# A change to a kernel

A Trainium2 kernel in Tile. Each change is traced through the code before it is run; then its result is given, and at the end why.

## The reference

~~~python
import numpy as np
import jax
import jax.numpy as jnp
def _softmax(x, axis=-1):
    return jax.nn.softmax(x, axis=axis)
def _gelu(x):
    return jax.nn.gelu(x, approximate=True)
def _silu(x):
    return jax.nn.silu(x)
def _sigmoid(x):
    return jax.nn.sigmoid(x)
def _layernorm(x, axis=-1, eps=1e-05):
    m = jnp.mean(x, axis=axis, keepdims=True)
    v = jnp.var(x, axis=axis, keepdims=True)
    return (x - m) / jnp.sqrt(v + eps)
def _scatter_add(tgt, idx, src, axis=0):
    return tgt.at[idx].add(src)
def _segment_sum(src, seg, n):
    return jax.ops.segment_sum(src, seg, n)
kernel_name = 'mk_gnn_preln_d1_gnn_r8_ca77dd'
def setup_inputs(seed: int=0):
    np.random.seed(seed)
    _w = jnp.asarray
    def _rec_inputs():
        import jax
        import jax.numpy as jnp
        _gk = jax.random.key(seed)
        x = -0.000202 + 1 * jax.random.normal(jax.random.fold_in(_gk, 1), (6250, 128), jnp.float32)
        src = jax.random.randint(jax.random.fold_in(_gk, 2), (200000,), 0, 6250, jnp.int32)
        dst = jnp.minimum((6250 * jax.random.uniform(jax.random.fold_in(_gk, 3), (200000,)) ** 2.0).astype(jnp.int32), 49999)
        _o = jnp.argsort(dst, stable=True)
        src = src[_o]
        dst = dst[_o]
        edge_attr_20 = jax.random.uniform(jax.random.fold_in(_gk, 11), (200000, 20), jnp.float32, 0.0, 1)
        edge_weight1 = jax.random.uniform(jax.random.fold_in(_gk, 13), (200000, 1), jnp.float32, 0.0, 1)
        return (x, src, dst, edge_attr_20, edge_weight1)
    x, src, dst, edge_attr_20, edge_weight1 = _rec_inputs()
    def _L0_gnn_setup():
        import jax, jax.numpy as jnp
        import numpy as np
        N_ATOMS = 6250
        N_PAIRS = 200000
        F = 128
        NF = 128
        RBF = 20
        LOG2 = float(np.log(2.0))
        def shifted_softplus(x):
            return jax.nn.softplus(x) - LOG2
        key = jax.random.key(seed)
        ks = jax.random.split(key, 12)
        inv = lambda n: 1.0 / np.sqrt(n)
        return {'atomic_embedding': jax.random.normal(ks[0], (N_ATOMS, F), jnp.float32), 'pair_indices': jax.random.randint(ks[1], (2, N_PAIRS), 0, N_ATOMS, jnp.int32), 'f_ij': jax.random.uniform(ks[2], (N_PAIRS, RBF), jnp.float32), 'f_ij_cutoff': jax.random.uniform(ks[3], (N_PAIRS, 1), jnp.float32), 'W_in': jax.random.normal(ks[4], (F, NF), jnp.float32) * inv(F), 'W_f1': jax.random.normal(ks[5], (RBF, NF), jnp.float32) * inv(RBF), 'b_f1': jnp.zeros((NF,), jnp.float32), 'W_f2': jax.random.normal(ks[6], (NF, NF), jnp.float32) * inv(NF), 'b_f2': jnp.zeros((NF,), jnp.float32), 'W_o1': jax.random.normal(ks[7], (NF, F), jnp.float32) * inv(NF), 'b_o1': jnp.zeros((F,), jnp.float32), 'W_o2': jax.random.normal(ks[8], (F, F), jnp.float32) * inv(F), 'b_o2': jnp.zeros((F,), jnp.float32)}
    _L0_gnn_all = _L0_gnn_setup()
    _L0_gnn_in = {k: v for k, v in _L0_gnn_all.items() if k in ('W_in', 'W_f1', 'b_f1', 'W_f2', 'b_f2', 'W_o1', 'b_o1', 'W_o2', 'b_o2')}
    del _L0_gnn_all
    return {'x': x, 'src': src, 'dst': dst, 'edge_attr_20': edge_attr_20, 'edge_weight1': edge_weight1, 'L0_gnn_W_in': _L0_gnn_in['W_in'], 'L0_gnn_W_f1': _L0_gnn_in['W_f1'], 'L0_gnn_b_f1': _L0_gnn_in['b_f1'], 'L0_gnn_W_f2': _L0_gnn_in['W_f2'], 'L0_gnn_b_f2': _L0_gnn_in['b_f2'], 'L0_gnn_W_o1': _L0_gnn_in['W_o1'], 'L0_gnn_b_o1': _L0_gnn_in['b_o1'], 'L0_gnn_W_o2': _L0_gnn_in['W_o2'], 'L0_gnn_b_o2': _L0_gnn_in['b_o2']}
def reference(x, src, dst, edge_attr_20, edge_weight1, L0_gnn_W_in, L0_gnn_W_f1, L0_gnn_b_f1, L0_gnn_W_f2, L0_gnn_b_f2, L0_gnn_W_o1, L0_gnn_b_o1, L0_gnn_W_o2, L0_gnn_b_o2):
    import jax
    import jax.numpy as jnp
    def _L0_gnn_ref(atomic_embedding, pair_indices, f_ij, f_ij_cutoff, W_in, W_f1, b_f1, W_f2, b_f2, W_o1, b_o1, W_o2, b_o2):
        import jax, jax.numpy as jnp
        import numpy as np
        N_ATOMS = 6250
        N_PAIRS = 200000
        F = 128
        NF = 128
        RBF = 20
        LOG2 = float(np.log(2.0))
        def shifted_softplus(x):
            return jax.nn.softplus(x) - LOG2
        idx_i = pair_indices[0]
        idx_j = pair_indices[1]
        x = atomic_embedding @ W_in
        W_ij = shifted_softplus(f_ij @ W_f1 + b_f1) @ W_f2 + b_f2
        W_ij = W_ij * f_ij_cutoff
        x_ij = x[idx_j] * W_ij
        out = jax.ops.segment_sum(x_ij, idx_i, num_segments=N_ATOMS)
        return shifted_softplus(out @ W_o1 + b_o1) @ W_o2 + b_o2
    edge_index = jnp.stack([src, dst])
    h = jnp.maximum(_layernorm(x, axis=-1), 0.0)
    x = x + _L0_gnn_ref(h, edge_index, edge_attr_20, edge_weight1, L0_gnn_W_in, L0_gnn_W_f1, L0_gnn_b_f1, L0_gnn_W_f2, L0_gnn_b_f2, L0_gnn_W_o1, L0_gnn_b_o1, L0_gnn_W_o2, L0_gnn_b_o2)
    return x
_drawn_inputs = setup_inputs
def setup_inputs(seed=0):
    import zlib
    import numpy as np
    out = dict(_drawn_inputs(seed))
    spreads = {'L0_gnn_b_f1': (0.0, 0.1),
     'L0_gnn_b_f2': (0.0, 0.1),
     'L0_gnn_b_o1': (0.0, 0.1),
     'L0_gnn_b_o2': (0.0, 0.1)}
    factors = {}
    for name, (base, spread) in spreads.items():
        noise = np.random.default_rng([zlib.crc32(name.encode()), seed]).standard_normal(out[name].shape)
        drawn = base * np.exp(spread * noise) if base else spread * noise
        out[name] = jnp.asarray(drawn.astype(out[name].dtype))
    for name, factor in factors.items():
        out[name] = (out[name] * factor).astype(out[name].dtype)
    return out
~~~

## The kernel

This version passes the check below. Parts that the changes do not touch are left out, as marked.

~~~python
from contextlib import ExitStack
import concourse.bass as bass
import concourse.tile as tile
from concourse import mybir
from concourse._compat import with_exitstack
F32 = mybir.dt.float32
BF16 = mybir.dt.bfloat16
I32 = mybir.dt.int32
I16 = mybir.dt.int16
F16 = mybir.dt.float16
AF = mybir.ActivationFunctionType
ALU = mybir.AluOpType
AX = mybir.AxisListType
PSUM = bass.MemoryType.PSUM
DRAM = bass.MemoryType.DRAM
SP = mybir.EngineType.SP
EPS = 1e-5
P = 128
SC = 1024
SEG = 512
GRP = 16
# ... lines 22 to 34 stand in the diff
LCAP = 7
PW = 387
MW = 388
PREP_GAP = 9
TAIL_AHEAD = 5
WIN = 21
WSEG = 256
HB = 64
NR = 3 * WIN
NACC = 4
FPARTS = ((0, 3), (3, 2), (5, 1))
CQ = 16
EARLY_N = 256
ZMAX = 60.0
@with_exitstack
def tile_gnn(ctx: ExitStack, tc: tile.TileContext, x, fB, cT, srcT, srcr, dstr, win_, wf1, wf2, bias, bo1c, wo1,
             wo2, consts, ident, cmap, out, n_edges):
    nc = tc.nc
    N = out.shape[0]
    NP = x.shape[0]
    NB, RB, BE = fB.shape
    EP = NB * BE
    KF = 6 * RB
    K1 = KF + 3
    FE = RB * BE // P
    NSC = EP // SC
    HALF = NSC // 2
    spread = big(NSC)
    NCH = -(-n_edges // P)
    NQ = -(-NCH // 4)
    NPT = NP // P
    groups = node_groups(NP)
    tgroups = [(g * 512, min(4, (NP - g * 512) // P)) for g in range(-(-NP // 512))]
    NG = len(groups)
    caps = base_caps(NP, NSC)
    ACC_R = NP + P
    GN = NP // GRP
# ... lines 72 to 78 stand in the diff
    splain = [q for q in range(NQ) if q not in mpi]
    plain = {q: n for n, q in enumerate(splain)}
    NS = len(splain)
    LB, LE = listed(NS) if spread else (0, 0)
    CE = min(128, EP // P) if spread else EP // P
    CB = min(4 * NS + 64, EP // P) if spread else 0
    lend = splain[LE - 1] if LE else 0
    scat = [0] * (NQ + 60)
    for q in splain:
        scat[q + (2 if LB <= plain[q] < LE else 4)] += min(4, NCH - 4 * q)
    NW = (LE - LB) // SW
    LR = P * NW
    wend = [splain[LB + SW * (w + 1) - 1] for w in range(NW)]
    for w in range(NW):
        scat[wend[w] + 16] += 1
    for q in mpq[1::2] + mpq[-1:] * (len(mpq) % 2):
        scat[q + 10] += 1
    RET = max(120, sum(scat) - 64)
    ret_at = min(i for i in range(len(scat)) if sum(scat[:i + 1]) >= RET)
    cp = ctx.enter_context(tc.tile_pool(name="cp", bufs=1))
    dp = ctx.enter_context(tc.tile_pool(name="dp", bufs=1, space=DRAM))
    edge = ctx.enter_context(ExitStack())
    ld = edge.enter_context(tc.tile_pool(name="ld", bufs=3))
    wk = edge.enter_context(tc.tile_pool(name="wk", bufs=2))
    sp_ = edge.enter_context(tc.tile_pool(name="sp", bufs=4))
    ps = edge.enter_context(tc.tile_pool(name="ps", bufs=2, space=PSUM))
    accs = []
    for k in range(NACC):
        a_ = dp.tile([ACC_R + LR, P], F32, name=f"acc{k}")
        accs.append(a_)
    tab = dp.tile([NP * 3, P], BF16, name="tab")
# ... lines 110 to 130 left out
    wo2_sb = cp.tile([P, P], F32, name="wo2_sb")
    accT = cp.tile([P, NP], F32, name="accT")
    zero = accT[:, :ACC_R // ZR]
    wgtb = cp.tile([P, 1], BF16, name="wgtb")
    iotw = cp.tile([P, GN // 2 + SLOTS], F16, name="iot")
    iot = iotw[:, GN // 2:]
    tri = cp.tile([P, P], BF16, name="tri")
    onesb = cp.tile([P, P], BF16, name="onesb")
    onesf = cp.tile([P, P], F32, name="onesf")
    thr = cp.tile([P, GRP - 1], F32, name="thr")
    ge = cp.tile([P, 4 * RKQ, GRP + 1], BF16, name="ge")
    dropT = cp.tile([P, EP // P], BF16, name="dropT")
    mos = []
    for i in range(2):
        mo_ = cp.tile([P, PW + 1], BF16, name=f"mo{i}")
        mos.append(mo_)
    rowid = con[:, 0:1]
    wgt = con[:, 1:2]
    wgt2 = con[:, 2:3]
    trash = con[:, 3:4]
    half = con[:, 4:5]
    lane = con[:, 13:14]
    off = con[:, 14:15]
    def zero_piece(eng, k, j, parts=1):
        v = accs[k][:ACC_R].rearrange("(p t) f -> p (t f)", p=P).rearrange("p (r e) -> r p e", r=ZR)
        w = ACC_R // ZR // parts
        for h in range(parts):
            eng.dma_start(v[j][:, h * w:(h + 1) * w], zero[:, :w])
    def zero_list(k, j):
        v = accs[k][ACC_R:].rearrange("(p t) f -> p (t f)", p=P)
        w = LR // ZL
        nc.sync.dma_start(v[:, j * w:(j + 1) * w], zero[:, :w])
    def rows(t, o, T):
        n = min(T, 2)
        return t[o:o + T * P, :].rearrange("(h p t) f -> p h (t f)", p=P, t=n)
    def wide(t, T):
        return t.rearrange("p (h t) f -> p h (t f)", t=min(T, 2))
    def nodes(t, o, T):
        return t[:, o:o + T * P].rearrange("f (h p t) -> f h t p", p=P, t=min(T, 2))
    def tiles(t, T):
        return t[:, :T].rearrange("f (h t) p -> f h t p", t=min(T, 2))
    def xt_load(g):
        o, T = groups[g]
        nc.sync.dma_start(wide(x_sb[:, o // P:o // P + T], T), rows(x, o, T))
    pst = {}
    def prep_stat(g):
        o, T = groups[g]
        bn = wk.tile([P, 4, 6], F32, tag="bn", name="bn", bufs=1)
        mv = wk.tile([P, 4, 2], F32, tag="mv", name="mv", bufs=1)
        for t in range(T):
            nc.vector.bn_stats(bn[:, t], x_sb[:, o // P + t])
        for t in range(T):
            nc.vector.bn_aggr(mv[:, t], bn[:, t])
        var = wk.tile([P, 4], F32, tag="var", name="var", bufs=1)
        nc.vector.tensor_scalar(var[:, :T], mv[:, :T, 1], EPS, None, op0=ALU.add)
        pst[g] = {"mv": mv, "var": var}
    def prep_rs0(g):
        T = groups[g][1]
        r0 = wk.tile([P, 4], F32, tag="r0", name="r0", bufs=1)
        nc.scalar.activation(r0[:, :T], pst[g]["var"][:, :T], AF.Ln)
        nc.scalar.activation(r0[:, :T], r0[:, :T], AF.Exp, scale=-0.5)
        pst[g]["r0"] = r0
# ... lines 193 to 224 left out
        x3 = wk.tile([P, 2, 3, P], BF16, tag="x3", name="x3", bufs=1)
        nc.scalar.copy(x3[:, :T, 0], pst[g]["xs"][:, :T])
        pst[g]["x3"] = x3
    def prep_rm(g):
        T = groups[g][1]
        rm = wk.tile([P, 2, P], F32, tag="rm", name="rm", bufs=1)
        nc.vector.tensor_tensor(rm[:, :T], pst[g]["xs"][:, :T], pst[g]["x3"][:, :T, 0], op=ALU.subtract)
        pst[g]["rm"] = rm
    def prep_x2(g):
        T = groups[g][1]
        nc.scalar.copy(pst[g]["x3"][:, :T, 1], pst[g]["rm"][:, :T])
    def prep_x3(g):
        o, T = groups[g]
        w = T * P
        x3 = pst[g]["x3"]
        nc.vector.tensor_tensor(x3[:, :T, 2], pst[g]["rm"][:, :T], x3[:, :T, 1], op=ALU.subtract)
        tab_write(g)
    def tab_write(g):
        o, T = groups[g]
        nc.sync.dma_start(tab[o * 3:(o + T * P) * 3, :].rearrange("(p t k) f -> p t k f", t=T, k=3),
                          pst[g]["x3"][:, :T])
        del pst[g]
    def fb_load(b):
        t_ = ld.tile([P, FE], F32, tag="fb", name="fb", bufs=2)
        nc.sync.dma_start(t_, fB[b].rearrange("r e -> (r e)").rearrange("(p e) -> p e", p=P))
        fst[b] = {"f": t_}
    def fb_1(b):
# ... lines 252 to 260 stand in the diff
    def fb_3(b):
        nc.scalar.copy(fst[b]["f3"][:, 1], fst[b]["fr"])
    def fb_4(b):
        f3 = fst[b]["f3"]
        nc.vector.tensor_tensor(f3[:, 2], fst[b]["fr"], f3[:, 1], op=ALU.subtract)
        nc.sync.dma_start(fsd[b].rearrange("g (p e) -> p g e", p=P), f3)
        del fst[b]
    def load_sc(s):
        n = min(SC, NQ * SEG - s * SC)
        pp, hh, nh = s % HALF, s // HALF, n // SEG
        top = caps[s]
        ft = fts[s % len(fts)]
        b, o = s * SC // BE, s * SC % BE
        for g, m in FPARTS:
            nc.sync.dma_start(ft[g * RB:(g + m) * RB, :n],
                              fsd[b, :m].rearrange("g (r e) -> (g r) e", r=RB)[:, o:o + n])
        rb = ld.tile([P, SEG], BF16, tag="rb", name="rb")
        for j in range(nh):
            nc.sync.dma_start(rb[j * HB:(j + 1) * HB], reld[s:s + 1, j * SEG:(j + 1) * SEG].to_broadcast([HB, SEG]))
        wn = ld.tile([P, 2, P], BF16, tag="wn", name="wn")
        _, regs = nc.values_load_multi_w_load_instructions(
            base_i[pp:pp + 1, hh, 0:2 * nh], engines=[SP], min_val=0, max_val=top,
            skip_runtime_bounds_check_because="clamped on the chip to [0, top]")
        for k in range(2 * nh):
            j, c = divmod(k, 2)
            nc.sync.dma_start(wn[j * HB:j * HB + NR, c, :], tab[bass.ds(regs[k] * 3, NR), :])
        loads[s] = (ft, rb, wn)
    def s1_pe(q):
# ... lines 289 to 291 left out
        nc.tensor.matmul(z, ws, ft[:K1, j * SEG:(j + 1) * SEG], start=True, stop=True)
# ... lines 293 to 297 left out
    def s1_ln(q):
        a = st[q]["a"]
        nc.scalar.activation(a, a, AF.Ln, bias=half, scale=0.5)
# ... lines 301 to 309 left out
    def sb_load(k):
        qs = splain[2 * k:2 * k + 2]
        t_ = ld.tile([P, 2 * SEG], I16, tag="sb", name="sb", bufs=4)
        for j, q in enumerate(qs):
# ... lines 314 to 316 left out
            o = q % 2 * SEG
            nc.sync.dma_start(t_[:, j * SEG:(j + n) * SEG],
                              src16[q // 2:q // 2 + 1, o:o + n * SEG].to_broadcast([P, n * SEG]))
        sbs[k] = t_
    def plainq(q):
        return q not in mpi and not LB <= plain[q] < LE
    def s1_eq(q):
# ... lines 324 to 327 left out
        v = sbs[n // 2][:, n % 2 * SEG:(n % 2 + 1) * SEG]
# ... lines 329 to 366 left out
    def l_index(w):
# ... lines 368 to 380 left out
        ji = sp_.tile([P, 4 * SW], I32, tag="lji", name="lji", bufs=2)
# ... lines 382 to 405 left out
    def l_load(j):
        t_ = wk.tile([P, NACC, P], F32, tag="f3", name="lm", bufs=2)
        lst["m", j] = t_
        for k in range(NACC):
            o = l_base(j)
            nc.sync.dma_start(t_[:, k], accs[k][o:o + P, :])
    def l_start(j):
        mp["L", j] = {"so": idl[:, j:j + 1]}
    def l_dg(j):
        dg = wk.tile([P, P], F32, tag="h", name="ldg", bufs=1)
        nc.scalar.mul(dg, idt, idl[:, j:j + 1])
        mp["L", j]["dg"] = dg
    def l_same(j):
        eq = wk.tile([P, P], F32, tag="rm", name="leq", bufs=1)
        nc.vector.tensor_scalar(eq, mp["L", j].pop("row")[:, :P], idl[:, j:j + 1], None, op0=ALU.is_equal)
        mp["L", j]["eq"] = eq
    def l_sum(j):
        t = ps.tile([P, 512], F32, tag="B", name="lsum", bufs=4)
        for k in range(NACC):
            nc.tensor.matmul(t[:, :P], mp["L", j]["eq"], lst["m", j][:, k], start=(k == 0), stop=(k == NACC - 1))
        nc.tensor.matmul(t[:, P:P + 1], mp["L", j]["eq"], wgt, start=True, stop=True)
        mp["L", j]["sum"] = t
    def l_copy(j):
        s = sp_.tile([P, 132], F32, tag="os", name="os", bufs=4)
        nc.scalar.copy(s[:, :P + 1], mp["L", j].pop("sum")[:, :P + 1])
        mp["L", j]["os"] = s
    def l_ji(j):
        jd = sp_.tile([P, 2], F32, tag="ojd", name="ojd", bufs=3)
        nc.vector.tensor_scalar(jd[:, 0:1], idl[:, j:j + 1], trash, None, op0=ALU.subtract)
        nc.vector.scalar_tensor_tensor(jd[:, 1:2], mp["L", j]["os"][:, P:P + 1], wgt2, jd[:, 0:1], op0=ALU.is_lt,
                                       op1=ALU.mult)
        mp["L", j]["jd"] = jd
# ... lines 438 to 503 left out
    def s3_ji(q):
        if not plainq(q):
            return
        ji = sp_.tile([P, 4], I32, tag="ji", name="ji")
# ... lines 508 to 527 left out
    def rank_group(r):
        qs = mpq[RKQ * r:RKQ * r + RKQ]
        nc4 = 4 * len(qs)
        srcf = wk.tile([P, 4 * RKQ], F32, tag="srcf", name="srcf", bufs=1)
        o = 4 * (NS + RKQ * r)
# ... lines 533 to 537 left out
        G = wk.tile([P, 4 * RKQ, GRP], BF16, tag="G", name="G", bufs=1)
        nc.vector.tensor_tensor(G[:, :nc4], ge[:, :nc4, :GRP], ge[:, :nc4, 1:], op=ALU.subtract)
        cnt = wk.tile([P, 4 * RKQ], F32, tag="cnt", name="cnt", bufs=1)
        nc.vector.tensor_reduce(cnt[:, :nc4], ge[:, :nc4, 1:GRP], axis=AX.X, op=ALU.add)
        loc = wk.tile([P, 4 * RKQ], F32, tag="loc", name="loc", bufs=1)
        nc.vector.scalar_tensor_tensor(loc[:, :nc4], cnt[:, :nc4], float(-GN), srcf, op0=ALU.mult, op1=ALU.add)
        ext = wk.tile([P, 4 * RKQ, 3], BF16, tag="ext", name="ext")
# ... lines 545 to 555 left out
    def rank_count(r):
# ... lines 557 to 560 left out
    def rank_own(r):
        n = rk[r]["n"]
        pr = wk.tile([P, 4 * RKQ, GRP], F32, tag="pr", name="pr", bufs=1)[:, :n]
        nc.vector.tensor_tensor(pr, rk[r]["ps"][:, :n * GRP].rearrange("p (x g) -> p x g", g=GRP), rk[r]["G"],
                                op=ALU.mult)
        rank = wk.tile([P, 4 * RKQ], F32, tag="rank", name="rank", bufs=1)[:, :n]
        nc.vector.tensor_reduce(rank, pr, axis=AX.X, op=ALU.add)
        ov = wk.tile([P, 4 * RKQ], BF16, tag="ov", name="ov", bufs=1)[:, :n]
# ... lines 569 to 574 left out
    def rank_slot(r):
# ... lines 576 to 578 left out
        a = wk.tile([P, 4 * RKQ], F32, tag="ra", name="ra", bufs=1)[:, :n]
        nc.vector.scalar_tensor_tensor(a, rk[r]["cnt"], float(CAP), rk[r]["rank"], op0=ALU.mult, op1=ALU.add)
        t = wk.tile([P, 4 * RKQ], F32, tag="rt", name="rt", bufs=1)
# ... lines 582 to 586 left out
        pos = wk.tile([P, 4 * RKQ], F32, tag="pos", name="pos")
        nc.vector.scalar_tensor_tensor(pos[:, :n], tn, 4096.0, a, op0=ALU.mult, op1=ALU.add)
        o = 4 * (NS + RKQ * r)
        nc.vector.tensor_copy(dropT[:, o:o + n], tn)
        rk[r] = {"pos": pos, "ext": rk[r]["ext"]}
    def perm_oh(q):
        r, j = divmod(mpi[q], RKQ)
        pm = wk.tile([P, 4, SLOTS], BF16, tag="pm", name="pm")
        for c in range(4):
            nc.vector.tensor_scalar(pm[:, c], iot[:, :SLOTS], rk[r]["pos"][:, 4 * j + c:4 * j + c + 1], None,
                                    op0=ALU.is_equal)
        mp.setdefault(q, {})["pm"] = pm
# ... lines 599 to 603 left out
    def part_rem(q, k):
# ... lines 605 to 609 left out
    def part_ext(q):
        r, j = divmod(mpi[q], RKQ)
        nc.scalar.copy(mp[q]["pt"][:, :, 3 * P:PW], rk[r]["ext"][:, 4 * j:4 * j + 4])
    def permute(q, s):
        t = ps.tile([P, 512], F32, tag="B", name="pq", bufs=4)
        for c in range(4):
            nc.tensor.matmul(t[:, :PW], mp[q]["pm"][:, c, s * P:(s + 1) * P], high(mp[q]["pt"][:, c:c + 1, :PW])[:, 0],
# ... lines 617 to 621 left out
    def over_pe(q):
        qs = mpq[mpi[q] // 2 * 2:mpi[q] + 1]
        t = ps.tile([P, 512], F32, tag="B", name="po", bufs=4)
        for c in range(4):
            for h, p in enumerate(qs):
                nc.tensor.matmul(t[h * OVC:(h + 1) * OVC, :PW], mp[p]["pm"][:, c, GRP * CAP:],
# ... lines 628 to 655 left out
    def over_sum(q):
# ... lines 657 to 661 left out
        mp[q]["sum"] = t
    def over_copy(q):
        s = sp_.tile([P, 132], F32, tag="os", name="os", bufs=4)
        nc.scalar.copy(s[:, :P + 4], mp[q].pop("sum")[:, :P + 4])
# ... lines 666 to 669 left out
    def over_int(q):
        ji = sp_.tile([P, 1], I32, tag="oji", name="oji", bufs=2)
# ... lines 672 to 675 left out
    def unit_oh(r, s, h):
        qs = round_quads(mpq, r)
# ... lines 678 to 683 left out
    def unit_pe(r, s):
# ... lines 685 to 688 left out
        qs = round_quads(mpq, r)
# ... lines 690 to 696 left out
    def unit_evac(r, s):
        for g, t in enumerate(un.pop((r, s))):
            o = (4 * s + g) * GN
            v = accT[:, o:o + GN]
# ... lines 701 to 717 left out
    def load_idx(s, lo, hi, tag, **kw):
        dst_sb = wk.tile([HALF, hi - lo], I32, tag=tag, name="dst_sb", **kw)
        nc.sync.dma_start(dst_sb, dstr[s * HALF:(s + 1) * HALF, lo:hi])
        src_i = wk.tile([HALF, hi - lo], I32, tag=tag, name="src_i", **kw)
        nc.sync.dma_start(src_i, srcr[s * HALF:(s + 1) * HALF, lo:hi])
        idx[s, lo] = (dst_sb, src_i)
    def c_load(b):
        n = min(4 * CQ, EP // P - 4 * CQ * b)
        t_ = ld.tile([P, 4 * CQ], F32, tag="cb", name="cb", bufs=2)
        nc.sync.dma_start(t_[:, :n], cT[:, 4 * CQ * b:4 * CQ * b + n])
        late["c", b] = t_
    def src_cols(a, b):
        t_ = wk.tile([P, b - a], I32, tag="f3", name="srci", bufs=2)
        nc.sync.dma_start(t_, srcT[:, a:b])
        late["srci"] = t_
    def src_narrow(a, b, eng):
        eng.tensor_copy(srcT_sb[:, a:b], late["srci"])
    def src_cast(s, lo, hi, eng, tag, **kw):
        s16 = wk.tile([HALF, hi - lo], I16, tag=tag, name="s16", **kw)
        eng.tensor_copy(s16, idx[s, lo][1])
        nc.sync.dma_start(src16[s * HALF:(s + 1) * HALF, lo:hi], s16)
    with tc.manual_schedule():
        nc.scalar.preload_act_table_set("natural_log_exp_and_others")
        nc.gpsimd.memset(zero, 0.0)
# ... lines 742 to 751 left out
        fb_load(0)
        nc.scalar.dma_start(idt, ident)
        load_idx(0, 0, SC, "pm")
# ... lines 755 to 764 left out
        base_i = cp.tile([HALF, 2, SC // WSEG], I32, name="base_i")
        ext = cp.tile([HALF, 6], F32, name="ext")
# ... lines 767 to 777 left out
            p = wk.tile([rows, 3, P], BF16, tag="e", name=f"{tag}_parts", bufs=3)
            r = wk.tile([rows, P], F32, tag="xc", name=f"{tag}_rem")
            nc.vector.tensor_copy(p[:, 0], src)
            nc.vector.tensor_tensor(r, src, p[:, 0], op=ALU.subtract)
            nc.vector.tensor_copy(p[:, 1], r)
            nc.vector.tensor_tensor(p[:, 2], r, p[:, 1], op=ALU.subtract)
            nc.vector.tensor_scalar(dst, p[:, 0], con[:rows, c0:c0 + 1], None, op0=ALU.mult)
            for k in range(1, 3):
                nc.vector.scalar_tensor_tensor(dst, p[:, k], con[:rows, c0 + k:c0 + k + 1], dst, op0=ALU.mult,
                                               op1=ALU.add)
        def rel(s, lo, hi, tag, **kw):
            dst_sb = idx[s, lo][0]
            k0, k1 = lo // WSEG, hi // WSEG
            b_ = base_i[:, s, k0:k1]
            nc.vector.tensor_scalar(b_, dst_sb[:, ::WSEG], con[:HALF, 5 + s:6 + s], 0.0, op0=ALU.min, op1=ALU.max)
            rel_f = wk.tile([HALF, hi - lo], F32, tag="f3", name="rel_f", bufs=2)
            nc.vector.tensor_tensor(
                rel_f.rearrange("p (h e) -> p h e", e=WSEG), dst_sb.rearrange("p (h e) -> p h e", e=WSEG),
                b_.unsqueeze(2).to_broadcast([HALF, k1 - k0, WSEG]), op=ALU.subtract)
            rel_b = wk.tile([HALF, hi - lo], BF16, tag=tag, name="rel_b", **kw)
            nc.vector.tensor_scalar(rel_b, rel_f, 255.0, None, op0=ALU.min)
            nc.sync.dma_start(reld[s * HALF:(s + 1) * HALF, lo:hi], rel_b)
            return rel_f
        def rel_ext(k, rel_f):
            nc.vector.tensor_reduce(ext[:, k:k + 1], rel_f, axis=AX.X, op=ALU.max)
            nc.vector.tensor_reduce(ext[:, 3 + k:4 + k], rel_f, axis=AX.X, op=ALU.min)
        prep_stat(0)
        prep_rs0(0)
# ... lines 806 to 812 stand in the diff
        fb_3(0)
        fb_4(0)
        rel0 = rel(0, 0, SC, "pt")
        prep_x1(0)
        prep_rm(0)
        prep_x2(0)
        prep_x3(0)
        src_cast(0, 0, SC, nc.gpsimd, "pt")
        ws = cp.tile([K1, P], BF16, name="ws")
        split3(ws, w1f, K1, 7, "w1")
        load_sc(0)
        b2p = cp.tile([P, P], BF16, name="b2p")
        split3(b2p, bf, P, 10, "b2")
        b2rep = cp.tile([P, 4, P], BF16, name="b2rep")
        nc.gpsimd.tensor_copy(b2rep, b2p.unsqueeze(1).to_broadcast([P, 4, P]))
        for j in range(ZR * 4 // 10, ZR):
            zero_piece(nc.gpsimd, 0, j)
        for j in range(ZR):
            zero_piece(nc.gpsimd, 1, j)
        ms = []
        for i in range(2):
            m_ = cp.tile([P, 4, 132], F32, name=f"m{i}")
            nc.vector.tensor_copy(m_[:, :, 128:129], wgt.unsqueeze(1).to_broadcast([P, 4, 1]))
            ms.append(m_)
        for mo_ in mos:
            nc.vector.tensor_copy(mo_[:, PW:PW + 1], wgt)
        idl = cp.tile([P, max(NW, 1)], F32, name="idl")
        iotl = cp.tile([P, P + LCAP], F16, name="iotl")
        nc.vector.tensor_scalar(iotl, iotw[:, GN // 2:GN // 2 + P + LCAP], float(LCAP - 1), None, op0=ALU.subtract)
        sb_load(0)
        if NQ > 2:
            load_sc(1)
        if NB > 1:
            fb_load(1)
        hooks = {}
        def at(i, point, fn, *a):
            hooks.setdefault((i, point), []).append((fn, a))
        def run(i, point):
            for fn, a in hooks.pop((i, point), []):
                fn(*a)
        at(1 if spread else 0, "D2", rel_ext, 0, rel0)
        if CE < EP // P:
            w = (CE + 4 * NS) // 2
            for i, a, b in ((9, CE, w), (11, w, 4 * NS), (13, CB, EP // P)):
                at(i, "L", src_cols, a, b)
                at(i + 1, "D2", src_narrow, a, b, nc.vector)
# ... lines 859 to 865 stand in the diff
            idx[1, k * SEG] = (t_[:, 0], t_[:, 1])
        def half_piece(k):
            lo, hi = k * SEG, (k + 1) * SEG
            r = rel(1, lo, hi, "x3", bufs=1)
            src_cast(1, lo, hi, nc.vector, "h", bufs=1)
            rel_ext(1 + k, r)
        for k in range(2):
            at(k + 1 if spread else 0, "L", half_load, k)
            at(2 * k + 3 if spread else 0, "D2", half_piece, k)
        for j in range(ZR):
            at(Z2[j] if spread else 0, "L", zero_piece, nc.sync, 2, j)
        for j in range(ZR):
            at(Z3[j] if spread else 0, "L", zero_piece, nc.sync, 3, j)
        for g in range(1, NG):
            if not spread:
                xt_load(g)
                for fn in (prep_stat, prep_rs0, prep_norm, prep_tp, prep_relu, prep_mm, prep_x1, prep_rm, prep_x2,
                           prep_x3):
                    fn(g)
                continue
            t0 = prep_start(g)
            at(t0 - 3, "L", xt_load, g)
            at(t0 - 1, "D2", prep_stat, g)
            at(t0, "A1", prep_rs0, g)
            at(t0, "D2", prep_norm, g)
            at(t0 + 1, "PE2", prep_tp, g)
            at(t0 + 2, "A0", prep_relu, g)
            at(t0 + 2, "PE2", prep_mm, g)
            at(t0 + 3, "A0", prep_x1, g)
            at(t0 + 3, "DM", prep_rm, g)
# ... lines 896 to 908 stand in the diff
            at(t0 + 1, "D2", fb_4, b)
        busy = units | {prep_start(g) + k for g in range(1, NG) for k in range(5)}
        mid = clear(NQ // 2, busy, 2) - 6 if spread else 0
        def late_loads():
            nc.sync.dma_start(bo2b, bias[1:2, :].to_broadcast([P, P]))
            nc.sync.dma_start(bo1_sb, bo1c)
            nc.sync.dma_start(wo1_sb, wo1)
            nc.sync.dma_start(wo2_sb, wo2)
        def late_bias():
            nc.vector.tensor_scalar(nbo1, bo1_sb, -1.0, None, op0=ALU.mult)
            bb = wk.tile([P, 1, P], F32, tag="rm", name="bb", bufs=1)
            nc.vector.tensor_copy(bb[:, 0], bo1_sb.to_broadcast([P, P]))
            bps = ps.tile([P, 4, P], F32, tag="B", name="bps", bufs=4)
            nc.tensor.matmul(bps[:, 0], bb[:, 0], wo2_sb, start=True, stop=True)
            late["bps"] = bps
        def late_add():
            nc.vector.tensor_tensor(bo2b, bo2b, late["bps"][:, 0], op=ALU.add)
        def bound_abs():
            t_ = wk.tile([K1, P], F32, tag="h", name="wabs", bufs=1)
            nc.scalar.activation(t_, w1f, AF.Abs)
            v_ = wk.tile([K1, P], F32, tag="rm", name="wsel", bufs=1)
            nc.vector.tensor_copy(v_, con[:K1, 15:16].to_broadcast([K1, P]))
            late["wabs"] = t_, v_
        def bound_sum():
            t_ = ps.tile([P, 512], F32, tag="B", name="gps", bufs=4)
            nc.tensor.matmul(t_[:, :P], late["wabs"][1], late["wabs"][0], start=True, stop=True)
            late["gps"] = t_
# ... lines 936 to 941 left out
        def large_any():
            t_ = ps.tile([P, 512], F32, tag="B", name="lps", bufs=4)
            nc.tensor.matmul(t_[:, 0:1], onesf, zcol[:, 2:3], start=True, stop=True)
            late["lps"] = t_
        def large_all():
            nc.vector.tensor_scalar(zcol[:, 3:4], late["lps"][:, 0:1], 0.0, None, op0=ALU.is_gt)
        def r0_load(g):
            o, T = tgroups[g]
            t_ = ld.tile([P, 4, P], F32, tag="fb", name="r0t", bufs=2)
            nc.sync.dma_start(wide(t_[:, :T], T), rows(accs[0], o, T))
            pst["r", g] = t_
# ... lines 953 to 958 left out
        def r0_add(g):
            o, T = tgroups[g]
            v = nodes(accT, o, T)
# ... lines 962 to 965 left out
            nc.vector.tensor_tensor(v, v, bo2b.unsqueeze(1).to_broadcast([P, n, P]),
                                    op=ALU.add)
        if spread:
            k = clear(mid + 9, busy, 2)
            at(k - 1, "D2", bound_abs)
            at(k, "PE2", bound_sum)
            at(k + 1, "D0", bound_max)
            k = clear(NQ - 1, busy, 2)
            at(k - 1, "D2", large_own)
            at(k, "PE2", large_any)
            at(k + 1, "D0", large_all)
        else:
            for fn in (bound_abs, bound_sum, bound_max):
                at(0, "D0", fn)
            for fn in (large_own, large_any, large_all):
                at(NQ + 1, "D0", fn)
        at(mid, "L", late_loads)
        at(mid + 6 if spread else 0, "PE2", late_bias)
        at(mid + 7 if spread else 0, "D0", late_add)
        for t in range(0, NPT, 4):
            i = mid + 8 * (t // 4) if spread else 0
            at(min(i + 9, NQ + 1), "D2", x_bias, t)
        r0_at = 0
        for g in range(len(tgroups)):
            i = clear(max(r0_at + 1, ret_at + 5), units)
            r0_at = i
            at(i - 2, "L", r0_load, g)
# ... lines 993 to 1004 stand in the diff
            if not LB <= 2 * k < LE:
                at(max(0, splain[2 * k] - 2), "L", sb_load, k)
        for w in range((LE - LB) // SW):
# ... lines 1008 to 1015 stand in the diff
                    at(i + k, "DM", l_eq, kk)
                i = clear(i + 2, units)
                at(i, "PE2", l_count, (LB + SW * w) // 4 + g)
                at(i + 1, "D0", l_dup, w, g)
            i += 1
            at(i, "D0", l_scan, w)
            i = clear(i, units)
            at(i, "PE2", l_before, w)
            at(i + 1, "D0", l_index, w)
            assert i + 1 <= splain[LB + SW * w] + 1
            at(i + 2, "D2", l_id, w)
            i = clear(i + 3, units)
            at(i, "PE2", l_place, w)
            at(i + 1, "D0", l_take, w)
            i = clear(wend[w] + 12, units)
            at(i, "L", l_start, w)
            at(i, "A0", l_dg, w)
            at(i, "PE2", over_row, ("L", w))
            at(i + 1, "D0", l_same, w)
            k = clear(i + 1, units)
            at(k - 1, "L", l_load, w)
            at(k, "PE2", l_sum, w)
            at(k + 1, "A0", l_copy, w)
            at(k + 1, "DM", l_ji, w)
            at(k + 1, "A2", over_int, ("L", w))
            at(k + 2, "S", over_scatter, ("L", w))
        if LE:
            for k in range(NACC):
                for j in range(ZL):
# ... lines 1045 to 1052 stand in the diff
                    at(q + 3, "PE2", permute, q, s)
                for s in range(4):
                    at(q + 3, "PE2", perm_out, q, s)
            else:
                for s in range(4):
                    at(q + 3 + s // 2, "PE2", permute, q, s)
                    at(q + 4 + s // 2, "A0", perm_out, q, s)
            if mpi[q] % 2 or q == mpq[-1]:
                k = mpq[mpi[q] + 1] + 1 if mpi[q] + 1 < len(mpq) else q + 3
                at(k, "PE1", over_pe, q)
                at(k, "PE1", over_out, q)
                at(q + 5, "DM", over_idx, q)
                at(q + 6, "A0", over_dg, q)
                k = clear(q + 6, units)
                at(k, "PE2", over_row, q)
                at(k + 1, "D0", over_eq, q)
                k = clear(q + 8, units)
                at(k, "PE2", over_sum, q)
                at(k + 1, "A0", over_copy, q)
                at(k + 1, "DM", over_ji, q)
                at(k + 1, "A2", over_int, q)
                at(k + 2, "S", over_scatter, q)
        last = mpq[-1]
        for r in range(len(mpq) // RND):
            for s, k in enumerate(unit_slots(mpq, r)):
                at(k - (1 if (k - MP0) % sum(MPGAPS) == UOFF[1] and k < last else 2), "D2", unit_oh, r, s, 0)
                at(k - 1, "D2", unit_oh, r, s, 1)
                at(k, "PE2", unit_pe, r, s)
                at(k + 1, "D1", unit_evac, r, s)
        banked = (prep_tp, prep_mm, rank_count, rank_over, permute, over_pe, over_row, over_sum, late_bias, r0_tp,
                  l_count, l_sum, l_before, l_place)
        full = {-1: False}
        r0_end = r0_at
        s1_pe(0)
        for i in range(max(NQ + 7, last + 16, r0_end + 2, lend + 24)):
            if i % 2 == 0 and i // 2 + 2 <= (NQ - 1) // 2:
                load_sc(i // 2 + 2)
            run(i, "L")
            run(i, "D0")
            if i < NQ:
                s1_oh(i)
            run(i, "D1")
            if 0 <= i - 1 < NQ:
                s1_eq(i - 1)
            if 0 <= i - 1 < NQ:
                s2_pe_x(i - 1)
                s2_pe_w(i - 1)
            if i + 1 < NQ:
                s1_pe(i + 1)
            if i < NQ:
                s1_exp(i)
                s1_ln(i)
            if 0 <= i - 3 < NQ and not full[i - 1]:
                s3_copy(i - 3, 0)
                s3_copy(i - 3, 1)
            run(i, "A0")
            if 0 <= i - 4 < NQ:
                s3_ji(i - 4)
            run(i, "A1")
            if 0 <= i - 1 < NQ:
                s2_copy(i - 1)
            run(i, "DM")
            if 0 <= i - 1 < NQ:
# ... lines 1116 to 1122 stand in the diff
                s3_pe(i - 2)
                if full[i]:
                    s3_copy(i - 2, 0)
                    s3_copy(i - 2, 1)
            run(i, "PE2")
            run(i, "A2")
            run(i, "D2")
            if 0 <= i - 4 < NQ and plainq(i - 4):
                s3_scatter(i - 4)
            if 0 <= i - 2 < NQ and i - 2 not in mpi and not plainq(i - 2):
                s3_scatter(i - 2)
            run(i, "S")
        assert not hooks, hooks.keys()
    nc.sync.dma_start(dropd, dropT)
    dmax = cp.tile([P, 1], F32, name="dmax")
    nc.vector.tensor_reduce(dmax, dropT, axis=AX.X, op=ALU.max)
    flagf = cp.tile([HALF, 6], F32, name="flagf")
    nc.vector.tensor_scalar(flagf[:, 0:3], ext[:, 0:3], float(WIN), None, op0=ALU.is_ge)
    nc.vector.tensor_scalar(flagf[:, 3:6], ext[:, 3:6], 0.0, None, op0=ALU.is_lt)
    fps = ps.tile([1, 8], F32, tag="A", name="fps", bufs=4)
    nc.tensor.matmul(fps[:, 0:6], onesc[:HALF], flagf, start=True, stop=True)
    nc.tensor.matmul(fps[:, 6:7], onesc, dmax, start=True, stop=True)
    flag1 = cp.tile([1, 1], F32, name="flag1")
    nc.vector.tensor_reduce(flag1, fps[:, 0:7], axis=AX.X, op=ALU.max)
    nc.vector.tensor_tensor(flag1, flag1, zcol[0:1, 3:4], op=ALU.max)
    flagi = cp.tile([1, 3], I32, name="flagi")
    nc.vector.tensor_scalar(flagi[:, 2:3], flag1, 0.0, None, op0=ALU.is_gt)
# ... lines 1150 to 1152 left out
    with tc.For_i(0, redo, 1):
        anew = nc.values_load(flagi[:, 1:2], min_val=0, max_val=1, skip_runtime_bounds_check_because="0 or 1")
        with tc.For_i(0, anew, 1):
            nc.vector.memset(accT, 0.0)
# ... lines 1157 to 1161 left out
        with tc.For_i(0, trips, 1) as ci:
            dcol = wk.tile([P, 1], I32, bufs=1, tag="dcol", name="dcol")
# ... lines 1164 to 1166 left out
            scol = wk.tile([P, 1], I32, bufs=1, tag="scol", name="scol")
# ... lines 1168 to 1171 left out
            cm = wk.tile([1, 1], I32, bufs=1, tag="cm", name="cm")
# ... lines 1173 to 1177 left out
            sb = wk.tile([P, P], I32, bufs=1, tag="oeq", name="fsb")
# ... lines 1179 to 1204 left out
            nc.scalar.activation(e, e, AF.Ln, bias=half, scale=0.5)
# ... lines 1206 to 1222 left out
            ji = wk.tile([P, 1], I32, bufs=1, tag="fji", name="fji")
# ... lines 1224 to 1227 left out
    la = ctx.enter_context(tc.tile_pool(name="la", bufs=TAIL_AHEAD + 2))
    tk = ctx.enter_context(tc.tile_pool(name="tk", bufs=3))
    pt = ctx.enter_context(tc.tile_pool(name="pt", bufs=2, space=PSUM))
    with tc.manual_schedule():
        tl = {}
        TG = len(tgroups)
        def t_load(g, k):
            o, T = tgroups[g]
            t_ = la.tile([P, 4, P], F32, tag=f"a{k}", name="ta_in")
            nc.sync.dma_start(wide(t_[:, :T], T), rows(accs[k], o, T))
            tl.setdefault(g, {})[k] = t_
# ... lines 1239 to 1252 left out
        def t_cp(g):
            o, T = tgroups[g]
            oT = tk.tile([P, 4, P], F32, tag="oT", name="oT")
            nc.vector.tensor_tensor(tiles(oT, T), tiles(tl[g]["tp"], T), nodes(accT, o, T), op=ALU.add)
# ... lines 1257 to 1262 left out
        def t_ln(g):
# ... lines 1264 to 1269 left out
            nc.scalar.activation(l[:, :w], e[:, :w], AF.Ln, bias=half, scale=0.5)
# ... lines 1271 to 1323 left out
def sorted_quads(nq):
    qs, q = [], MP0
    while q < nq - MPEND:
        qs.append(q)
        q += MPGAPS[(len(qs) - 1) % len(MPGAPS)]
    return qs if len(qs) % RND <= EXTRA else qs[:len(qs) // RND * RND]
def round_quads(qs, r):
    last = len(qs) // RND - 1
    return qs[r * RND:] if r == last else qs[r * RND:(r + 1) * RND]
def unit_slots(qs, r):
    if r == len(qs) // RND - 1:
        return [qs[-1] + 6 + 2 * s for s in range(4)]
    per, end = sum(MPGAPS), qs[RND * r + RND - 1] + 5
    return [i for i in range(end, end + 4 * per) if (i - MP0) % per in UOFF][:4]
def listed(ns):
    k = (ns - LEARLY - LLATE) // SW
    b = (ns - LLATE - SW * k) // 4 * 4
    return b, b + SW * k
def unit_its(qs):
    return {i for r in range(len(qs) // RND) for i in unit_slots(qs, r)}
def clear(i, busy, n=1):
    while any(i + k in busy for k in range(n)):
        i += 1
    return i
def node_groups(n):
    first = min(EARLY_N, n)
    return [(0, first // P)] + [(o, min(2, (n - o) // P)) for o in range(first, n, 256)]
# ... lines 1351 to 1357 stand in the diff
    caps = []
    for s in range(n_sc):
        ready = n
        if big(n_sc) or s < 2:
            for g in range(1, len(groups)):
                if prep_start(g) + 3 >= 2 * s - 4:
                    ready = groups[g][0]
                    break
        caps.append(ready - WIN)
    return caps
def _layout(inputs):
    import numpy as np
    p = "L0_gnn_"
    x = np.asarray(inputs["x"])
    src, dst = np.asarray(inputs["src"]), np.asarray(inputs["dst"])
    f, c = np.asarray(inputs["edge_attr_20"]), np.asarray(inputs["edge_weight1"])
    n, e = x.shape[0], src.shape[0]
    rb = f.shape[1]
    be = 4 * SC
    np_ = -(-n // P) * P
    ep = -(-e // be) * be
    pad = ep - e
    xp = np.pad(x, ((0, np_ - n), (0, 0)))
    fp = np.pad(f, ((0, pad), (0, 0)))
    srcp = np.concatenate([src, (np.arange(pad) * (n // P) % n).astype(src.dtype)])
    dstp = np.pad(dst, (0, pad), mode="edge")
    n_sc = ep // SC
# ... lines 1385 to 1398 left out
    mq = sorted_quads(nq)
# ... lines 1400 to 1446 left out
~~~

## The check

Each version is built for the chip and then run in the instruction-level simulator with its race detector on. The run must end, and the outputs must be finite and agree with the reference within bounds. A version can fail by a data race, a semaphore race, a deadlock, NaN or inf, wrong values, a read of memory that it has not written, or a refusal by the build. The simulator fills memory that was never written with NaN and refuses most reads of bytes that still belong to an earlier tile. Tile gives a tile its slot at its first write; tiles of one tag take their slots in the order in which the code first writes them, while other ready work may be reordered; a deadlock over slots is found when the kernel is built.

## Change 1, to the kernel above

~~~diff
--- before.py
+++ after.py
@@ -22,13 +22,13 @@
 CAP = 32
 OVC = 64
 SLOTS = GRP * CAP + OVC
-MP0 = 8
-MPGAPS = (2, 2, 2, 3)
+MP0 = 2
+MPGAPS = (2, 2, 2, 2, 2, 2, 2, 3)
 MPEND = 0
 RND = 8
 EXTRA = 0
 RKQ = 8
-UOFF = (2, 6)
+UOFF = (2, 6, 10, 14)
 SW = 16
 LEARLY = 8
 LLATE = 16
@@ -72,7 +72,7 @@
     ZR = 10 if ACC_R % 10 == 0 else 1
     ZL = 3
     K1_END, K2_END, K3_END = 2, 8, 140
-    Z2, Z3 = [0,0,1,1,2,2,3,3,4,4], [5+2*j for j in range(10)]
+    Z2, Z3 = [0,0,1,1,2,2,3,3,4,4], [5, 7, 9, 11, 13, 14, 16, 17, 19, 20]
     mpq = sorted_quads(NQ)
     mpi = {q: n for n, q in enumerate(mpq)}
     units = unit_its(mpq)
@@ -252,9 +252,8 @@
         f3 = wk.tile([P, 3, FE], BF16, tag="f3", name="f3", bufs=2)
         nc.scalar.copy(f3[:, 0], fst[b]["f"])
         fst[b]["f3"] = f3
-    def fb_max(b):
+    def fb_2(b):
         nc.vector.tensor_reduce(fmax[:, b:b + 1], fst[b]["f"], axis=AX.X, op=ALU.max, apply_absolute_value=True)
-    def fb_2(b):
         fr = wk.tile([P, FE], F32, tag="fr", name="fr", bufs=1)
         nc.vector.tensor_tensor(fr, fst[b]["f"], fst[b]["f3"][:, 0], op=ALU.subtract)
         fst[b]["fr"] = fr
@@ -806,7 +805,6 @@
         fb_1(0)
         prep_norm(0)
         prep_tp(0)
-        fb_max(0)
         fb_2(0)
         prep_relu(0)
         prep_mm(0)
@@ -859,7 +857,8 @@
         for b in range(1, -(-NQ // CQ)):
             at(CQ * b - CQ // 2, "L", c_load, b)
         def half_load(k):
-            t_ = wk.tile([HALF, 2, SEG], I32, tag="pm", name="half")
+            o = NP - 2 * (2 - k) * SEG
+            t_ = accT[:HALF, o:o + 2 * SEG].bitcast(I32).rearrange("p (a e) -> p a e", a=2)
             v = slice(k * SEG, (k + 1) * SEG)
             nc.sync.dma_start(t_[:, 0], dstr[HALF:2 * HALF, v])
             nc.sync.dma_start(t_[:, 1], srcr[HALF:2 * HALF, v])
@@ -896,13 +895,9 @@
             at(t0 + 3, "A2", prep_x2, g)
             at(t0 + 3, "D2", prep_x3, g)
         for b in range(1, NB):
-            t0 = 2
+            t0 = 2 if b == 1 else 8 * b - 8
             if b > 1:
-                t0 = 8 * b - 8
-                while (t0 - MP0 + 1) % sum(MPGAPS) not in UOFF:
-                    t0 -= 1
-                at(max(0, t0 - 6), "L", fb_load, b)
-            at(max(t0 - 3, 1), "D2", fb_max, b)
+                at(max(0, t0 - 3), "L", fb_load, b)
             at(t0, "A1", fb_1, b)
             at(t0, "D2", fb_2, b)
             at(t0 + 1, "A1", fb_3, b)
@@ -993,12 +988,12 @@
             at(i, "PE2", r0_tp, g)
             at(i + 1, "D0", r0_add, g)
         for r in range(-(-len(mpq) // RKQ)):
-            i = mpq[RKQ * r]
-            i = max(i, 6)
-            at(i - 6, "D2", rank_group, r)
-            at(i - 5, "PE2", rank_count, r)
-            at(i - 4, "D0", rank_own, r)
-            k = mpq[RKQ * r] if i == 6 else i - 2
+            i = max(mpq[RKQ * r], 5)
+            at(i - 5, "D2", rank_group, r)
+            k = clear(i - 4, units)
+            at(k, "PE2", rank_count, r)
+            at(k + 1, "D0", rank_own, r)
+            k = clear(k + 1, units)
             at(k, "PE2", rank_over, r)
             at(k + 1, "D0", rank_slot, r)
         for k in range(1, -(-NS // 2)):
@@ -1008,8 +1003,6 @@
             for g in range(4):
                 n = LB + SW * (w - 1) + 4 * g
                 i = splain[n] + 2 if w else 6 + 2 * g
-                while w and (i - MP0) % sum(MPGAPS) not in UOFF:
-                    i -= 1
                 for k in range(2):
                     kk = (LB + SW * w + 4 * g) // 2 + k
                     at(max(0, i + k - 2), "L", sb_load, kk)
@@ -1045,8 +1038,8 @@
                     at((0, 3, 6, 9)[k] + j + 1, "L", zero_list, k, j)
         for q in mpq:
             at(q + 1, "D2", perm_oh, q)
-            at(q + 2, "DR", part_rem, q, 1)
-            at(q + 2, "DR", part_rem, q, 2)
+            at(q + 2, "D2", part_rem, q, 1)
+            at(q + 2, "D2", part_rem, q, 2)
             at(q + 2, "A2", part_ext, q)
             if q + 4 in units:
                 for s in range(4):
@@ -1116,7 +1109,6 @@
                 s2_m(i - 1)
             if 0 <= i - 3 < NQ:
                 s3_idx(i - 3)
-            run(i, "DR")
             run(i, "PE1")
             full[i] = sum(fn in banked for fn, _ in hooks.get((i, "PE2"), [])) > 2
             if 0 <= i - 2 < NQ:
@@ -1351,7 +1343,7 @@
 def big(n_sc):
     return n_sc >= 64
 def prep_start(g):
-    busy = unit_its(sorted_quads(4 * PREP_GAP * (g + 8)))
+    busy = unit_its(sorted_quads(4 * PREP_GAP * (g + 10)))
     return clear(7 + PREP_GAP * (g - 1), busy, 2) - 1
 def base_caps(n, n_sc):
     groups = node_groups(n)
~~~

### Trace

1. The hunks in order.
   - `MP0`, `MPGAPS`, `UOFF`: the list of permuted quads `mpq`, the plain list `splain`, the unit iterations, and all sizes derived from them (`NS`, `LB`, `LE`, `NW`, `LR`, `CB`).
   - `Z3`: iterations of the zero DMAs for `accs[3]`.
   - `fb_max` merged into `fb_2`: the write of `fmax` and the read of tag `fb`.
   - `half_load`: the buffer moves from tag `pm` to a piece of `accT`.
   - The `fb` hooks: `t0 = 8*b-8`, load at `t0-3`.
   - The rank hooks: new iterations, with `clear`.
   - List loop: the `while` alignment is gone.
   - `part_rem` moves from `DR` to `D2`, and `run(i, "DR")` is removed.
   - `prep_start`: horizon `g + 10`.

2. Sizes. `N` is 6250, so `NP` = 49·128 = 6272 and `ACC_R` = 6400. `ZR` = 10, and `zero` is 640 columns of `accT`. `EP` = 49·4096 = 200704, `NSC` = 196 (so `spread` holds), `HALF` = 98, `NB` = 49. `NCH` = 1563 and `NQ` = 391.

3. New quads: 2, 4, 6, 8, 10, 12, 14, 16, 19, and so on, 8 per 17 iterations. The last cycle is 376 to 390, all below 391, so there are 23·8 = 184, a multiple of `RND`. `NS` = 207. The old pattern had 8 + 9c + {0,2,4,6}: 171 quads, cut to 168, so `NS` was 223.

4. `half_load`. For k=0, `o` = 6272 − 2048 = 4224; for k=1, `o` = 5248, ending at 6272. Each piece is 1024 fp32 columns viewed as I32 `[98, 2, 512]`. Does it meet `zero` (columns 0 to 639)? No. Does it meet `unit_evac`? The first round ends at quad 16, so units start at 16+5=21: (21−2)%17 = 2, then 25, 29, 33. Evacuation starts at 22, while `half_piece` reads at iterations 3 and 5. Both DMA writes are issued at 1 and 2, before those reads. This closes by iteration numbers and by Tile's tracking.

5. Rank hooks, r=0: `i` = max(2,5) = 5, so `rank_group` is at 0, count at 1, own at 2, over at 2, slot at 3 `D0`. `perm_oh(2)` runs at 3 `D2`, after `D0`. r=1: quad 19, group at 14; its columns 860 to 891 lie below `CB` = 828+64 = 892. r=2 starts at 31, and `src_narrow` for columns from 892 ran at 14. Closed.

6. `fb`. `fb_4(b)` is at 8b−7, and `load_sc(4b)`, the first reader of `fsd[b]`, is at i = 8b−4. For b=1 the write is at 3 and the read at 4. The `fb` tag has 2 slots, and each load precedes its use by three iterations. `fmax` for b=48 is written at 376, before `large_own` near 389. Closed.

7. Units against permutes. Quad offsets modulo 17 are 0, 2, …, 14; `q + 3` gives 3, 5, …, 15, 0, never a unit offset {2,6,10,14}. `q + 4` meets 6, 10, 14, and there the branch puts all four permutes at `q+3`, where `full` becomes true and `s3_copy` frees its slots first. `over_pe` falls at offsets 5, 9, 13, 1, and for the last quad at 393, none a unit. The bank use inside `unit_pe` is left out.

8. `prep_start`. Horizon 36·(g+10) is at least 396, so the artificial last round stays far past 7+9(g−1); for the last g=24 the horizon is 1224 against 214. `base_caps` uses the same function. Closed.

9. List loop, and `assert i + 1 <= splain[LB + SW * w] + 1`. `listed(207)`: k = 183//16 = 11, b = (207−16−176)//4·4 = 12, so `LB` = 12, `LE` = 188. For w=0 the `l_index` iteration is 16, and `splain[12]` is 22. For w≥1, i is `splain[16w+8]` + 5 plus at most one for each of two `clear` calls, hence at most +7, while four plain quads span 7 or 8. The assertion holds on every w. Does the `rm` slot held between `l_same` and `l_sum` catch `prep_rm`? The `l_same` iterations up to the last `prep_rm` are 65, 95, 125, 154, 184, 215; the nearby `prep_rm` iterations are 63, 72, 92, 100, 126, 155, 181, 189, 216. No meeting.

10. End of the loop: its length is at least 390+16 = 406. The last unit is at 402 and its evacuation at 403; the last `over_sum` clears to 399 and the scatter to 401. `assert not hooks` is not disturbed by these.

11. `part_rem` in `D2` of q+2 still precedes the permutes at q+3. Its body is left out, but the tags and consumers printed stay in that order.

12. Zeroing of the list region. `NW` = (188−12)/16 = 11, so `LR` = 1408. Before it was (223−24)//16 = 12, `LR` = 1536. In `zero_list`, `v = accs[k][ACC_R:]` is viewed as `[128, LR]`: 11 rows of 128 floats per partition, 1408 columns. `w = LR // ZL`, with `ZL = 3` unchanged. Do three pieces cover it? Old: 1536/3 = 512 exactly. New: 1408//3 = 469, and 3·469 = 1407. Column 1407 of every partition is not written: feature 127 of rows `ACC_R + 11p + 10`, 128 rows in each of the four accumulators.

13. Does anything else write those floats first? `zero_piece` stops at `ACC_R`. The list scatter bodies are left out; if they accumulate, as the zeroing implies, they add to the unwritten float and keep its NaN. The Trainium skill's DMA page says an accumulate reads its destination and writes it later.

14. Are they read? `l_load` copies `accs[k][o:o + P, :]`, all 128 features. With the list blocks one after another, each 128-row block holds 11 or 12 of the rows equal to 10 modulo 11. `l_sum` multiplies `eq` by that tile on TensorE and sums over the 128 rows, so one NaN in feature 127 spoils that feature for every output row, as 0·NaN is NaN. `l_copy` moves it to `os` and `over_scatter` carries it on. By the code, this path leads on to the node sums and the output.

15. The moved half buffer, the rank timing and the assertion close with numbers. The uncovered column follows from constants and occurs on every schedule: DRAM never written, filled with NaN, taken into a sum. The forecast is NaN on the way to the output; a report as an unwritten read is the second possibility, a slot deadlock in the denser unit pattern a distant third.

Verdict before the run: it produces NaN or inf (chance of passing: 4 in 100).

### Result

The version produced NaN or inf.

~~~text
NonfiniteError: acc0_72 has 12 nan elements, 0.0732421875%
~~~

## Trying a fix

Step 12: `w = LR // ZL` leaves column 1407 unwritten. The message's 0.0732421875% is 12 of 16384, a 128 by 128 block; `acc0` matches `accs[0]`, and 12 is one of step 14's row counts per block. The pieces must cover the remainder too.

~~~diff
--- before.py
+++ after.py
@@ -159,6 +159,7 @@
     def zero_list(k, j):
         v = accs[k][ACC_R:].rearrange("(p t) f -> p (t f)", p=P)
-        w = LR // ZL
-        nc.sync.dma_start(v[:, j * w:(j + 1) * w], zero[:, :w])
+        w = -(-LR // ZL)
+        n = min(w, LR - j * w)
+        nc.sync.dma_start(v[:, j * w:j * w + n], zero[:, :n])
     def rows(t, o, T):
         n = min(T, 2)
~~~

The pieces are now 470, 470 and 468 columns wide, together 1408, and each fits the 640 columns of `zero`. Their number and iterations stay the same, the last at 12, before `unit_evac` first writes `accT` at 22. So every float of the list region is zeroed. The remaining risk is a second fault that the NaN hid, such as a race or wrong values in the denser quad pattern, in left-out bodies. A slot deadlock weighs little, since the build and its deadlock test were already passed. Chance of passing: 85 in 100.

The patched version passed the check.

The pass confirms that full cover of the list region removes the NaN and that no second fault was hidden under this check; the patched version was not run on a chip. The patch cures the fault, adds no DMA and gives up no part of the change. `zero_piece` floors its width in the same way; 6400 // 10 = 640 is exact with `parts` = 1.

## Why change 1 failed

The deciding rule is the check's own: memory never written is NaN. The kernel before the change was protected only because its `LR` of 1536 is a multiple of `ZL`, so the floor lost nothing. On a chip (not run) those floats would hold leftover contents and, by the code, enter `l_sum`, so results could be harmed wherever they were not zero.

The trace in hindsight. The forecast was right. Step 12 decided it, and its arithmetic holds.

Step 6 is false in "each load precedes its use by three iterations": `fb_load(1)` is issued before the loop and `fb_1` for b=1 runs at iteration 2; three holds for b above 1. The step's conclusion does not suffer.

Step 13 guessed at the left-out scatter bodies, and step 14 at `l_base`; the count in the message agrees with "11 or 12" but does not pin the access. Step 11 rested on the left-out body of `part_rem`.

The failing run already showed that the build went through, so the assertion of step 9 held and no slot deadlock was found. The patched version's pass adds that the moved half buffer, the rank hooks and the denser units brought no fault that this check finds.

To carry over. When a change resizes a buffer that is cleared in pieces of a computed width, recompute the size and check that the pieces together still cover all of it and stay inside it.
